# A change to a kernel

A Trainium2 kernel in raw Bass. Each change is traced through the code before it is run; then its result is given, and at the end why.

## The inputs

From the reference program:

~~~python
kernel_name = 'mk_gnn_resnorm_d1_gnn_r32_4e9b6c'
_drawn_inputs = setup_inputs
def setup_inputs(seed: int=0):
    np.random.seed(seed)
    _w = jnp.asarray
    def _rec_inputs():
        import jax
        import jax.numpy as jnp
        _gk = jax.random.key(seed)
        x = -0.000202 + 1 * jax.random.normal(jax.random.fold_in(_gk, 1), (3125, 128), jnp.float32)
        _s = jax.random.randint(jax.random.fold_in(_gk, 2), (25000,), 0, 3125, jnp.int32)
        _d = jax.random.randint(jax.random.fold_in(_gk, 3), (25000,), 0, 3125, jnp.int32)
        _loop = jnp.arange(3125, dtype=jnp.int32)
        src = jnp.concatenate([_s, _d, _loop])
        dst = jnp.concatenate([_d, _s, _loop])
        _o = jnp.argsort(dst, stable=True)
        src = src[_o]
        dst = dst[_o]
        edge_attr_128 = -8.513e-05 + 0.999844 * jax.random.normal(jax.random.fold_in(_gk, 12), (53125, 128), jnp.float32)
        return (x, src, dst, edge_attr_128)
    x, src, dst, edge_attr_128 = _rec_inputs()
    def _L0_gnn_setup():
        import jax, jax.numpy as jnp
        import numpy as np
        N_NODES = 50000
        N_EDGES = 20000
        EMB = 128
        BN_EPS = 1e-05
        key = jax.random.key(seed)
        ks = jax.random.split(key, 8)
        node_feat = jax.random.normal(ks[0], (N_NODES, EMB), dtype=jnp.float32)
        edge_feat = jax.random.normal(ks[1], (N_EDGES, EMB), dtype=jnp.float32)
        src = jax.random.randint(ks[2], (N_EDGES,), 0, N_NODES, dtype=jnp.int64)
        dst = jax.random.randint(ks[3], (N_EDGES,), 0, N_NODES, dtype=jnp.int64)
        eps = jnp.zeros((1,), dtype=jnp.float32)
        W1 = jax.random.normal(ks[4], (EMB, 2 * EMB), dtype=jnp.float32) * (1.0 / np.sqrt(EMB))
        b1 = jnp.zeros((2 * EMB,), dtype=jnp.float32)
        gamma = jnp.ones((2 * EMB,), dtype=jnp.float32)
        beta = jnp.zeros((2 * EMB,), dtype=jnp.float32)
        W2 = jax.random.normal(ks[5], (2 * EMB, EMB), dtype=jnp.float32) * (1.0 / np.sqrt(2 * EMB))
        b2 = jnp.zeros((EMB,), dtype=jnp.float32)
        return {'node_feat': node_feat, 'edge_feat': edge_feat, 'src': src, 'dst': dst, 'eps': eps, 'W1': W1, 'b1': b1, 'gamma': gamma, 'beta': beta, 'W2': W2, 'b2': b2}
    _L0_gnn_all = _L0_gnn_setup()
    _L0_gnn_in = {k: v for k, v in _L0_gnn_all.items() if k in ('eps', 'W1', 'b1', 'gamma', 'beta', 'W2', 'b2')}
    del _L0_gnn_all
    return {'x': x, 'src': src, 'dst': dst, 'edge_attr_128': edge_attr_128, 'L0_gnn_eps': _L0_gnn_in['eps'], 'L0_gnn_W1': _L0_gnn_in['W1'], 'L0_gnn_b1': _L0_gnn_in['b1'], 'L0_gnn_gamma': _L0_gnn_in['gamma'], 'L0_gnn_beta': _L0_gnn_in['beta'], 'L0_gnn_W2': _L0_gnn_in['W2'], 'L0_gnn_b2': _L0_gnn_in['b2']}
def setup_inputs(seed=0):
    import zlib
    import numpy as np
    out = dict(_drawn_inputs(seed))
    spreads = {'L0_gnn_b1': (0.0, 0.1),
     'L0_gnn_gamma': (1.0, 0.2),
     'L0_gnn_beta': (0.0, 0.1),
     'L0_gnn_b2': (0.0, 0.1)}
    factors = {}
    for name, (base, spread) in spreads.items():
        noise = np.random.default_rng([zlib.crc32(name.encode()), seed]).standard_normal(out[name].shape)
        drawn = base * np.exp(spread * noise) if base else spread * noise
        out[name] = jnp.asarray(drawn.astype(out[name].dtype))
    for name, factor in factors.items():
        out[name] = (out[name] * factor).astype(out[name].dtype)
    return out
~~~

## The kernel

This version passes the check below. Parts that the changes do not touch are left out, as marked.

~~~python
from contextlib import ExitStack
import concourse.bass as bass
from concourse import mybir
ALU = mybir.AluOpType
ACT = mybir.ActivationFunctionType
AX_X = mybir.AxisListType.X
F32 = mybir.dt.float32
F16 = mybir.dt.float16
BF16 = mybir.dt.bfloat16
I32 = mybir.dt.int32
U32 = mybir.dt.uint32
P = 128
BANK = 512
LN_EPS = 1e-5
BN_EPS = 1e-5
ROWS = 2
GROUP = P * ROWS
WIN = 20
CHUNK = 3
STEPS_A = 11
ORDER = "CGCGCGCCGCGCGCCG"
A_C = ORDER.count("C")
A_G = ORDER.count("G")
HALF = 4
B_G = 5
RING = 4
RING_C = 3
SPARE = 120
PAD = 8192
PARTS = 3
def gnn_layer(nc, x, src, dst, edge, eps, w1, b1, gamma, beta, w2, b2, out):
    N, D = x.shape
    E = src.shape[0]
    H = w1.shape[1]
    HH = H // P
    NT = -(-N // P)
    NL = N - (NT - 1) * P
    NB = -(-N // BANK)
    Q = -(-E // (2 * GROUP))
    QW = 2 * GROUP
    QL = E - (Q - 1) * QW
    G = 2 * Q
    GL = E - (G - 1) * GROUP
    T = G * ROWS
    GC = STEPS_A * A_C
    STEPS_B = NT // B_G
    GF = A_G
    CHUNKS = A_C // CHUNK
    STEP_W = A_C + A_G
    WA = GF
    WB = WA + STEPS_A * STEP_W
    CB = 2 * -(-(GC * GROUP * N // E + SPARE // 2 + WIN) // 8)
    CNT = 4 * CB
    KEYS = NT * WIN
    HJ = 2 * ROWS
    assert D == P and H == HH * P and GL > 0 and Q <= P and 4 * Q <= BANK and QW - QL <= GL
    assert NT % B_G == 0 and WB + NT == G and KEYS <= BANK and CB <= BANK and NT == 4 * (NB - 1) + 1
    assert A_C == CHUNKS * CHUNK and A_C % RING_C == 0 and STEP_W % RING == 0 and HALF < B_G <= A_G
    place_c = [p for p in range(STEP_W) if ORDER[p] == "C"]
    place_g = [p for p in range(STEP_W) if ORDER[p] == "G"]
    def halves(n):
        return (0, HALF), (HALF, n)
    def width(b):
        return min(BANK, N - b * BANK)
    def rows_of(t):
        return NL if t == NT - 1 else P
    x_main = x[0:(NT - 1) * P, :].rearrange("(t p) d -> p t d", p=P)
    out_v = out[0:(NT - 1) * P, :].rearrange("(t p) d -> p t d", p=P)
    with ExitStack() as ctx:
        def sb(name, shape, dt=F32):
            return ctx.enter_context(nc.sbuf_tensor(name, shape, dt))
        def sem(name):
            return ctx.enter_context(nc.semaphore(name))
        big = sb("big", [P, NT * CNT // 2])
        at = [0]
        def part(n):
            v = big[:, at[0]:at[0] + n]
            at[0] += n
            assert at[0] <= NT * CNT // 2
            return v
        cnt = big[:, :].bitcast(F16).rearrange("p (t n) -> p t n", t=NT)
        cnt32 = big[:, :].rearrange("p (t n) -> p t n", t=NT)
        hT = part(HH * N).rearrange("p (h n) -> p h n", h=HH)
        yN = part(NT * D).rearrange("p (t d) -> p t d", d=D)
        oN = part(NT * D).rearrange("p (t d) -> p t d", d=D)
        hit_all = part(NB * BANK).rearrange("p (b n) -> p b n", b=NB)
        msg = part(ROWS * D).rearrange("p (j d) -> p j d", d=D)
        at[0] = 0
        srcf, dstf, dstm, keyf, lof = (part(QW)[0:Q, :] for _ in range(5))
        hiq, loq = (part(QW)[0:Q, :].bitcast(I32) for _ in range(2))
        xr = part(NT * D).rearrange("p (t d) -> p t d", d=D)
        at[0] = 0
        xN = sb("xN", [P, NT, D])
        xp = sb("xp", [P, NT, PARTS, D], BF16)
        aggT = sb("aggT", [P, N + WIN])
        w1_sb = sb("w1_sb", [P, H])
        w2_sb = sb("w2_sb", [P, HH, D])
        col = sb("col", [P, 3, HH])
        row = sb("row", [1, D + 1])
        ones = sb("ones", [P, P])
        zeros = sb("zeros", [P, P])
        diff = sb("diff", [P, P])
        ident = sb("ident", [P, P])
        iota_w = sb("iota_w", [P, HALF * ROWS, WIN])
        iota_k = sb("iota_k", [P, KEYS], F16)
        iota_b = sb("iota_b", [P, BANK])
        b2e = sb("b2e", [P, D + 1])
# ... lines 108 to 112 left out
        high = sb("high", [P, G])
        lowi = sb("lowi", [P, G], I32)
        gaps = sb("gaps", [P, 3, G])
        most = sb("most", [P, 4])
# ... lines 117 to 119 left out
        dcol = sb("dcol", [P, Q, HJ])
        rel = sb("rel", [P, T + 2 * B_G])
        key = sb("key", [P, T])
        nlo = sb("nlo", [P, Q, HJ])
        srci = sb("srci", [P, Q, HJ], I32)
        idx = sb("idx", [P, 2, HALF * ROWS], I32)
        ebuf = sb("ebuf", [P, CHUNKS, CHUNK, ROWS * D])
        erest = sb("erest", [P, CHUNKS, CHUNK, ROWS * D])
        elast = sb("elast", [P, CHUNKS, CHUNK, ROWS * D], BF16)
        egat = sb("egat", [P, A_G, ROWS * D])
        grow = sb("grow", [P, ROWS, D])
        hit = sb("hit", [P, CHUNKS, CHUNK * ROWS, WIN], BF16)
        hit_f = sb("hit_f", [P, A_G, ROWS, WIN])
        hit_k = sb("hit_k", [P, RING_C, ROWS, KEYS], F16)
        far = sb("far", [P, ROWS, P], F16)
        hit_l = sb("hit_l", [P, RING_C, ROWS, P], F16)
        bst = sb("bst", [P, HH, NB, 6])
        bag = sb("bag", [P, HH, 2])
# ... lines 138 to 150 left out
        ps = ctx.enter_context(nc.psum_tensor("ps", [P, 8, BANK], F32))
        SUMS = RING
# ... lines 153 to 182 left out
        s_hg = sem("s_hg")
# ... lines 184 to 186 left out
        s_cw = sem("s_cw")
        s_cc = sem("s_cc")
# ... lines 189 to 224 left out
        def upper(v):
            return v.bitcast(BF16).rearrange("p (c two) -> p c two", two=2)[:, :, 1]
# ... lines 227 to 234 left out
        def _(sp):
# ... lines 236 to 244 left out
                def group(g):
                    sp.dma_start(ebuf[:, 0, 0, :], edge_g[:, g, :]).then_inc(s_ge, 16)
# ... lines 247 to 254 left out
            with sp.Else():
                def chunk(c, a):
                    sp.dma_start(ebuf[:, a, :, :], edge_g[:, bass.ds(c * CHUNK, CHUNK), :]).then_inc(s_edge[a], 16)
                def slot(g, k):
                    sp.dma_start(egat[:, k, :], edge_g[:, bass.ds(g, 1), :].rearrange("p a c -> p (a c)")
                                 ).then_inc(s_eg[k], 16)
# ... lines 261 to 268 left out
                with sp.Fori(1, STEPS_A) as i:
                    for w in range(STEP_W):
                        if ORDER[w] == "G":
                            k = place_g.index(w)
                            sp.wait_ge(s_win, i * STEP_W + (WA - STEP_W + w + 1))
                            slot(i * A_G + (g0 + k), k)
                        elif place_c.index(w) % CHUNK == CHUNK - 1:
                            a = place_c.index(w) // CHUNK
                            sp.wait_ge(s_win, i * STEP_W + (WA - STEP_W + w + 1))
                            chunk(i * CHUNKS + a, a)
                gb = g0 + STEPS_A * A_G
                for k in range(B_G):
                    sp.wait_ge(s_win, WB - STEP_W + place_g[k] + 1)
                    slot(gb + k, k)
                with sp.Fori(1, STEPS_B - 1) as i:
                    for k in range(B_G):
                        sp.wait_ge(s_win, i * B_G + (WB - B_G + k + 1))
                        slot(i * B_G + (gb + k), k)
                for k in range(B_G - 1):
                    sp.wait_ge(s_win, G - 2 * B_G + k + 1)
                    slot(G - B_G + k, k)
                sp.wait_ge(s_win, G - B_G)
                sp.dma_start(egat[tail_r:tail_r + 1, B_G - 1, 0:D], tail_1).then_inc(s_tail, 16)
                sp.dma_start(egat[0:tail_r, B_G - 1, :], tail_v).then_inc(s_tail, 16)
                sp.wait_ge(s_tail, 32)
                sp.sem_inc(s_eg[B_G - 1], 16)
        @block.gpsimd
        def _(pool):
# ... lines 297 to 306 left out
            pool.wait_ge(s_flag, 1)
            flag = pool.value_load(wide[0:1, 0:1], min_val=0, max_val=1)
            src_c = srci[:, :, :].rearrange("p q k -> p (q k)")
            def gather(to, ix, op=ALU.bypass):
                pool.sem_inc(s_go, 1)
                return nc.gpsimd.indirect_dma_start(to, None, x[:, :], bass.IndirectOffsetOnAxis(ap=ix, axis=0),
                                                    compute_op=op)
            with pool.If(flag != 0):
                with pool.Fori(0, G) as g:
                    pool.wait_ge(s_gm, g * 2)
                    nc.gpsimd.tensor_copy(idx[:, 0, 0:ROWS], src_c[:, bass.ds(g * ROWS, ROWS)]).then_inc(s_gx, 1)
                    pool.wait_ge(s_gx, g + 1)
                    for j in range(ROWS):
                        gather(grow[:, j, :], idx[:, 0, j:j + 1]).then_inc(s_gg, 16)
                    pool.wait_ge(s_gg, g * 32 + 32)
            with pool.Else():
                def stage(g, a, n, count):
                    nc.gpsimd.tensor_copy(idx[:, a, 0:n * ROWS], src_c[:, bass.ds(g * ROWS, n * ROWS)]).then_inc(s_ix, 1)
                    pool.wait_ge(s_ix, count)
                def rows(a, k, loaded):
                    pool.wait_ge(s_eg[k], loaded)
                    for j in range(ROWS):
                        n = (k - a * HALF) * ROWS + j
                        gather(egat[:, k, j * D:(j + 1) * D], idx[:, a, n:n + 1], ALU.add).then_inc(s_gat[k], 16)
                def landed(k, done):
                    pool.wait_ge(s_gat[k], done * 16 * ROWS)
                for a, (k0, k1) in enumerate(halves(GF)):
                    stage(GC + k0, a, k1 - k0, a + 1)
                for a, (k0, k1) in enumerate(halves(GF)):
                    for k in range(k0, k1):
                        rows(a, k, 16)
                g0 = GC + GF
                with pool.Fori(1, STEPS_A + 1) as i:
                    for a, (k0, k1) in enumerate(halves(A_G)):
                        for k in range(k0, k1):
                            landed(k, i)
                        stage(i * A_G + (g0 - A_G + k0), a, k1 - k0, i * 2 + (a + 1))
                        for k in range(k0, k1):
                            rows(a, k, i * 16 + 16)
                for k in range(B_G, A_G):
                    landed(k, 1 + STEPS_A)
                gb = g0 + STEPS_A * A_G
                with pool.Fori(1 + STEPS_A, 1 + STEPS_A + STEPS_B) as i:
                    for a, (k0, k1) in enumerate(halves(B_G)):
                        for k in range(k0, k1):
                            landed(k, i)
                        stage(i * B_G + (gb - (1 + STEPS_A) * B_G + k0), a, k1 - k0, i * 2 + (a + 1))
                        for k in range(k0, k1):
                            rows(a, k, i * 16 + 16)
            pool.wait_ge(s_xt, NB)
            pool.wait_ge(s_xp, 1)
            pool.wait_ge(s_xr, 1)
            pool.wait_ge(s_e1, 2)
            nc.gpsimd.tensor_tensor(xN[:, :, :], xN[:, :, :], b2e[:, 0:D].unsqueeze(1).to_broadcast([P, NT, D]),
                                    ALU.add).then_inc(s_xb, 1)
        @block.scalar
        def _(act):
            act.dma_start(xN[:, 0:NT - 1, :], x_main).then_inc(s_x, 16)
            act.wait_ge(s_xz, 1)
            act.dma_start(xN[0:NL, NT - 1, :], x[(NT - 1) * P:N, :]).then_inc(s_x, 16)
            act.dma_start(row[0:1, 0:D], b2.unsqueeze(0)).then_inc(s_w, 16)
            act.dma_start(row[0:1, D:D + 1], eps.unsqueeze(0)).then_inc(s_w, 16)
            act.dma_start(w1_sb[:, :], w1).then_inc(s_w, 16)
            act.dma_start(w2_sb[:, :, :], w2.rearrange("(h p) d -> p h d", p=P)).then_inc(s_w, 16)
            for k, v in enumerate((b1, gamma, beta)):
                act.dma_start(col[:, k, :], v.rearrange("(h p) -> p h", p=P),
                              allow_slow_non_contiguous=True).then_inc(s_w, 16)
            act.wait_ge(s_cst, 2)
            nc.scalar.activation(warm[0:1, 0:1], ones[0:1, 0:1], ACT.Sqrt).then_inc(s_r0, 1)
            act.wait_ge(s_e1, 2)
            for b in range(NB):
                act.wait_ge(s_xt, b + 1)
                nc.scalar.activation(aggT[:, b * BANK:b * BANK + width(b)], ps[:, b % 2, 0:width(b)], ACT.Copy,
                                     scale=b2e[:, D:D + 1]).then_inc(s_xs, 1)
            act.wait_ge(s_flag, 1)
            flag = act.value_load(wide[0:1, 0:1], min_val=0, max_val=1)
            with act.If(flag == 0):
                def places(c, r, made):
                    for j in range(ROWS):
                        if j == 0:
                            act.wait_ge(s_hl, made)
                        last = nc.scalar.activation(far[:, j, :], iota_k[:, 0:P], ACT.Abs,
                                                    bias=nlo_c[:, bass.ds(c * ROWS + j, 1)])
                    last.then_inc(s_far, 1)
                    act.wait_ge(s_far, made)
                    nc.scalar.activation(hit_l[:, r, :, :], far[:, :, :], ACT.Relu, bias=ones[:, 0:1],
                                         scale=-1.0).then_inc(s_hl, 1)
                nc.scalar.activation(xp[:, :, 0, :], hi_x, ACT.Copy).then_inc(s_xp, 1)
                act.wait_ge(s_xr, 1)
                nc.scalar.activation(xp[:, :, 1, :], hi_r, ACT.Copy).then_inc(s_xp, 1)
                nlo_c = nlo[:, :, :].rearrange("p q k -> p (q k)")
                act.wait_ge(s_rel, 5)
                for c in range(RING_C - 1):
                    places(c, c, c + 1)
                with act.Fori(0, STEPS_A) as i:
                    for m in range(A_C):
                        c_next = i * A_C + (m + RING_C - 1)
                        act.wait_ge(s_cw, i * A_C + (m + RING_C))
                        places(c_next, (m + RING_C - 1) % RING_C, i * A_C + (m + RING_C))
                        first = act.value_load(lowi[0:1, bass.ds(i * A_C + m, 1)], min_val=0, max_val=CNT - WIN)
                        act.wait_ge(s_cw, i * A_C + (m + 1 + RING_C))
                        act.wait_ge(s_cc, i * A_C + (m + 1))
                        nc.scalar.activation(cnt[:, :, bass.ds(first + 1, WIN - 1)],
                                             ps[:, m % RING_C, 0:KEYS].rearrange("p (t n) -> p t n", n=WIN)[:, :, 1:WIN],
                                             ACT.Copy).then_inc(s_cc, 1)
            for b in range(NB):
                for h in range(HH):
                    n = b * HH + h
                    act.wait_ge(s_h, n + 1)
                    nc.scalar.activation(hT[:, h, b * BANK:b * BANK + width(b)], ps[:, n % 4, 0:width(b)],
                                         ACT.Identity, bias=col[:, 0, h:h + 1]).then_inc(s_hd, 1)
            act.wait_ge(s_bn, HH)
            nc.scalar.activation(sd[:, :], bag[:, :, 1], ACT.Sqrt, bias=epsc[:, 0:1]).then_inc(s_sd, 1)
            act.wait_ge(s_sc, 4)
            for b in range(NB):
                hb = hT[:, 0, b * BANK:b * BANK + width(b)]
                nc.scalar.activation(hb, hb, ACT.Relu, scale=scl[:, 0:1], bias=sft[:, 0:1]).then_inc(s_ra, 1)
            for b in range(NB):
                t0, t1 = 4 * b, min(4 * b + 4, NT)
                r = rows_of(t1 - 1)
                act.wait_ge(s_lg, t1)
                nc.scalar.activation(lsd[0:r, t0:t1], lag[0:r, t0:t1, 1], ACT.Sqrt,
                                     bias=epsc[0:r, 1:2]).then_inc(s_ls, 1)
                act.wait_ge(s_ln, b + 1)
                for t in range(t0, t1):
                    nc.scalar.activation(oN[0:r, t, :], yN[0:r, t, :], ACT.Identity, scale=lrs[0:r, t:t + 1],
                                         bias=lnb[0:r, t:t + 1]).then_inc(s_o, 1)
                act.wait_ge(s_o, t1)
                if t1 < NT:
                    act.dma_start(out_v[:, t0:t1, :], oN[:, t0:t1, :]).then_inc(s_out, 16)
                else:
                    act.dma_start(out[(NT - 1) * P:N, :], oN[0:NL, NT - 1, :]).then_inc(s_out, 16)
            act.wait_ge(s_out, 16 * NB)
        @block.tensor
        def _(pe):
            pe.wait_ge(s_cst, 2)
            pe.wait_ge(s_endd, 4)
            nc.tensor.matmul(ps[:, 2, 0:4 * Q], ones[0:Q, :], endd[:, :, :].rearrange("q k r -> q (k r)"),
                             start=True, stop=True).then_inc(s_bc, 1)
            pe.wait_ge(s_id, 1)
            for n, (a, need, count) in enumerate(((srcf, s_qs, 2), (dstm, s_q, 3), (keyf, s_q, 4), (lof, s_qs, 5))):
                pe.wait_ge(need, count)
                v = a.rearrange("q (h p j) -> q h j p", h=2, j=ROWS)
                for k in range(HJ):
                    last = nc.tensor.transpose(ps[:, 3 + n, k * Q:(k + 1) * Q], v[:, k // ROWS, k % ROWS, :],
                                               ident[0:Q, 0:Q])
                last.then_inc(s_turn, 1)
            pe.wait_ge(s_w, 112)
            nc.tensor.matmul(ps[:, 7, 0:D + 1], ones[0:1, :], row[0:1, :], start=True, stop=True).then_inc(s_b2e, 1)
            pe.wait_ge(s_x, 32)
            for b in range(NB):
                if b >= 2:
                    pe.wait_ge(s_xs, b - 1)
                for t in range(4 * b, min(4 * b + 4, NT)):
                    r = rows_of(t)
                    k = (t - 4 * b) * P
                    last = nc.tensor.transpose(ps[:, b % 2, k:k + r], xN[0:r, t, :], ident[0:r, 0:r])
                last.then_inc(s_xt, 1)
            pe.wait_ge(s_flag, 1)
            flag = pe.value_load(wide[0:1, 0:1], min_val=0, max_val=1)
            pe.wait_ge(s_xs, NB)
            pe.wait_ge(s_gz, 1)
            pe.wait_ge(s_rel, 5)
            with pe.If(flag != 0):
                pe.wait_ge(s_cst, 5)
                for b in range(NB):
                    last = nc.tensor.matmul(ps[:, b, :], zeros[:, :], iota_b[:, :], start=True, stop=False,
                                            skip_group_check=True)
                last.then_inc(s_gp, 1)
                with pe.Fori(0, G) as g:
                    for j in range(ROWS):
                        pe.wait_ge(s_gh, g * ROWS + j + 1)
                        for b in range(NB):
                            last = nc.tensor.matmul(ps[:, b, :], msg[:, j, :], hit_all[:, b, :], start=False,
                                                    stop=False, skip_group_check=True)
                        last.then_inc(s_gp, 1)
                for b in range(NB):
                    last = nc.tensor.matmul(ps[:, b, :], zeros[:, :], iota_b[:, :], start=False, stop=True,
                                            skip_group_check=True)
                last.then_inc(s_gp, 1)
                pe.wait_ge(s_agg, NB)
            with pe.Else():
                def edge_parts(v, rows_e, rest, last_part, h, start, stop):
                    for n, e in enumerate((upper(rows_e), upper(rest), last_part)):
                        last = nc.tensor.matmul(v, e, h, start=(start and n == 0), stop=(stop and n == 2))
                    return last
                def gathered(w, bank, k, landed):
                    pe.wait_ge(s_acc, w + 1)
                    pe.wait_ge(s_gat[k], landed)
                    for j in range(ROWS):
                        last = nc.tensor.matmul(ps[:, SUMS + bank, 0:WIN], egat[:, k, j * D:(j + 1) * D],
                                                hit_f[:, k, j, :], start=(j == 0), stop=(j == ROWS - 1))
                    last.then_inc(s_win, 1)
                for k in range(GF):
                    if k % HALF == 0:
                        pe.wait_ge(s_hg, k // HALF + 1)
                    gathered(k, k % RING, k, 16 * ROWS)
                with pe.Fori(0, STEPS_A) as i:
                    for w in range(STEP_W):
                        n = i * STEP_W + (WA + w)
                        bank = (WA + w) % RING
                        if ORDER[w] == "G":
                            k = place_g.index(w)
                            if k % HALF == 0:
                                pe.wait_ge(s_hg, i * 2 + (k // HALF + 3))
                            gathered(n, bank, k, i * (16 * ROWS) + 2 * 16 * ROWS)
                            continue
# ... lines 514 to 528 left out
                        last.then_inc(s_win, 1)
                        pe.wait_ge(s_hk, i * A_C + (m + 1))
                        pe.wait_ge(s_hl, i * A_C + (m + 2))
                        pe.wait_ge(s_ca, i * A_C + (m + 1))
                        for j in range(ROWS):
                            last = nc.tensor.matmul(ps[:, m % RING_C, 0:KEYS], hit_l[:, m % RING_C, j, :],
                                                    hit_k[:, m % RING_C, j, :], start=(j == 0), stop=(j == ROWS - 1))
                        last.then_inc(s_cw, 1)
                pe.wait_ge(s_xp, PARTS)
                pe.wait_ge(s_ca, GC + RING_C)
                for b in range(4):
                    nc.tensor.matmul(ps[:, b, 0:CB], zeros[:, 0:P].bitcast(BF16)[:, 0:P], cnt[:, 0, b * CB:(b + 1) * CB],
                                     start=True, stop=False, skip_group_check=True)
                with pe.Fori(0, STEPS_B) as i:
                    for k in range(B_G):
# ... lines 544 to 549 left out
                        if k % HALF == 0:
                            pe.wait_ge(s_hg, i * 2 + (2 * STEPS_A + k // HALF + 3))
                        pe.wait_ge(s_acc, i * B_G + (WB + k + RING))
                        gathered(i * B_G + (WB + k), k % RING, k, i * (16 * ROWS) + (2 + STEPS_A) * 16 * ROWS)
                for b in range(4):
                    last = nc.tensor.matmul(ps[:, b, 0:CB], zeros[:, 0:P].bitcast(BF16)[:, 0:P], cnt[:, 0, b * CB:(b + 1) * CB],
                                            start=False, stop=True, skip_group_check=True)
                last.then_inc(s_cw, 1)
                pe.wait_ge(s_agg, NB)
            for b in range(NB):
# ... lines 560 to 581 left out
        def _(dve):
# ... lines 583 to 585 left out
            nc.vector.tensor_scalar(ident[:, :], diff[:, :], 0.0, None, ALU.is_equal).then_inc(s_id, 1)
            nc.vector.memset(rel[:, T:T + 2 * B_G], -1.0).then_inc(s_rel, 1)
            nc.vector.memset(epsc[:, 0:1], BN_EPS).then_inc(s_id, 1)
            nc.vector.memset(epsc[:, 1:2], LN_EPS).then_inc(s_id, 1)
            nc.vector.memset(aggT[:, N:N + WIN], 0.0).then_inc(s_id, 1)
            dve.wait_ge(s_idx, 48)
            nc.vector.tensor_copy(dstf, dstq[:, :]).then_inc(s_q, 1)
# ... lines 593 to 613 left out
            dve.wait_ge(s_low, 2)
            nc.vector.tensor_copy(lowi[:, :], low[:, :]).then_inc(s_lowi, 1)
            nc.vector.tensor_tensor(gaps[:, 0, :], high[:, :], low[:, :], ALU.subtract).then_inc(s_low, 1)
            nc.vector.tensor_tensor(gaps[:, 1, 0:G - 1], low[:, 1:G], high[:, 0:G - 1], ALU.subtract).then_inc(s_low, 1)
# ... lines 618 to 634 left out
            dve.wait_ge(s_turn, 1)
            nc.vector.tensor_copy(srci[:, :, :], ps[:, 3, 0:T].rearrange("p (k q) -> p q k", q=Q)).then_inc(s_rel, 1)
            dve.wait_ge(s_rel, 2)
            dve.wait_ge(s_bad, 9)
# ... lines 639 to 648 left out
            dve.wait_ge(s_turn, 2)
            nc.vector.tensor_copy(dcol[:, :, :], ps[:, 4, 0:T].rearrange("p (k q) -> p q k", q=Q)).then_inc(s_dc, 1)
            dve.wait_ge(s_dc, 1)
            nc.vector.tensor_tensor(rel[:, 0:T].rearrange("p (g j) -> p g j", j=ROWS),
# ... lines 653 to 655 left out
            key_v = key[:, :].rearrange("p (q k) -> p q k", k=HJ)
            nc.vector.tensor_copy(key_v, ps[:, 5, 0:T].rearrange("p (k q) -> p q k", q=Q)).then_inc(s_dc, 1)
            dve.wait_ge(s_dc, 2)
            key_v = key[:, :].rearrange("p (g j) -> p g j", j=ROWS)
# ... lines 660 to 663 left out
            dve.wait_ge(s_b2e, 1)
            nc.vector.tensor_copy(b2e[:, :], ps[:, 7, 0:D + 1]).then_inc(s_e1, 1)
            dve.wait_ge(s_e1, 1)
            nc.vector.tensor_scalar(b2e[:, D:D + 1], b2e[:, D:D + 1], 1.0, None, ALU.add).then_inc(s_e1, 1)
# ... lines 668 to 670 left out
            dve.wait_ge(s_x, 32)
            flag = dve.value_load(wide[0:1, 0:1], min_val=0, max_val=1)
            with dve.If(flag != 0):
                dc = dcol[:, :, :].rearrange("p q k -> p (q k)")
                with dve.Fori(0, G) as g:
                    dve.wait_ge(s_ge, g * 16 + 16)
                    dve.wait_ge(s_gg, g * 32 + 32)
                    for j in range(ROWS):
# ... lines 679 to 681 left out
                        for b in range(NB):
                            last = nc.vector.tensor_scalar(hit_all[:, b, :], iota_b[:, :], float(b * BANK),
                                                           dc[:, bass.ds(g * ROWS + j, 1)], ALU.add, ALU.is_equal)
                        dve.wait_ge(s_gm, g * ROWS + (j + 1))
                        last.then_inc(s_gh, 1)
                dve.wait_ge(s_gp, G * ROWS + 2)
                for b in range(NB):
                    v = aggT[:, b * BANK:b * BANK + width(b)]
                    nc.vector.tensor_tensor(v, v, ps[:, b, 0:width(b)], ALU.add).then_inc(s_agg, 1)
            with dve.Else():
                def hits(g, to, n):
                    r = rel[:, bass.ds(g * ROWS, n * ROWS)]
                    return nc.vector.tensor_tensor(to, iota_w[:, 0:n * ROWS, :],
                                                   r.unsqueeze(2).to_broadcast([P, n * ROWS, WIN]), ALU.is_equal)
                def hits_c(c, a):
                    hits(c * CHUNK, hit[:, a, :, :], CHUNK).then_inc(s_hc, 1)
                def hits_g(g, half, n):
                    k0, k1 = halves(n)[half]
                    hits(g + k0, hit_f[:, k0:k1, :, :].rearrange("p k j n -> p (k j) n"), k1 - k0).then_inc(s_hg, 1)
                def hits_k(c, r):
                    for j in range(ROWS):
                        last = nc.vector.tensor_scalar(hit_k[:, r, j, :], iota_k[:, :], key[:, bass.ds(c * ROWS + j, 1)],
                                                       None, ALU.is_equal)
                    last.then_inc(s_hk, 1)
                def flat(v):
                    return v.rearrange("p k d -> p (k d)")
                def rest_c(a, landed):
                    dve.wait_ge(s_edge[a], landed)
                    e = flat(ebuf[:, a, :, :])
                    nc.vector.tensor_tensor(flat(erest[:, a, :, :]), e, upper(e), ALU.subtract).then_inc(s_er, 1)
                def last_c(a, made):
                    e = flat(erest[:, a, :, :])
                    dve.wait_ge(s_er, made)
                    nc.vector.tensor_tensor(flat(elast[:, a, :, :]), e, upper(e), ALU.subtract).then_inc(s_ec, 1)
                def add_window(w, bank, g, most_v=N - 1):
                    first = dve.value_load(lowi[0:1, bass.ds(g, 1)], min_val=0, max_val=most_v)
                    dve.wait_ge(s_win, w + 1)
                    dve.wait_ge(s_acc, w + RING)
                    v = aggT[:, bass.ds(first, WIN)]
                    nc.vector.tensor_tensor(v, v, ps[:, SUMS + bank, 0:WIN], ALU.add).then_inc(s_acc, 1)
                    return first
                def add_first(c, r, first):
                    dve.wait_ge(s_cc, c + 2)
                    v = cnt[:, :, bass.ds(first, 1)]
                    nc.vector.tensor_tensor(v, v, ps[:, r, 0:KEYS].rearrange("p (t n) -> p t n", n=WIN)[:, :, 0:1],
                                            ALU.add).then_inc(s_ca, 1)
                g0 = GC + GF
                gb = g0 + STEPS_A * A_G
                nc.vector.memset(tick[:, 1:2], 0.0).then_inc(s_acc, RING)
                for half in range(2):
                    hits_g(GC, half, GF)
                nc.vector.tensor_tensor(xr, xN[:, :, :], hi_x, ALU.subtract).then_inc(s_xr, 1)
                dve.wait_ge(s_xr, 1)
                nc.vector.tensor_tensor(xp[:, :, 2, :], xr, hi_r, ALU.subtract).then_inc(s_xp, 1)
                for k in range(HALF):
                    add_window(k, k % RING, GC + k)
                rest_c(0, 16)
                hits_c(0, 0)
                last_c(0, 1)
                hits_g(g0, 0, A_G)
                nc.vector.memset(tick[:, 3:4], 0.0).then_inc(s_cc, 1)
                nc.vector.memset(tick[:, 0:1], 0.0).then_inc(s_hl, 1)
                for c in range(2):
                    hits_k(c, c)
                dve.wait_ge(s_xp, PARTS)
                nc.vector.memset(cnt32[:, :, 0:1], 0.0).then_inc(s_ca, RING_C)
                nc.vector.memset(cnt32[:, :, (CNT - SPARE) // 2:CNT // 2], 0.0).then_inc(s_cw, RING_C)
                for k in range(HALF, GF):
                    add_window(k, k % RING, GC + k)
                hits_g(g0, 1, A_G)
                def step_a(i, last_step):
                    firsts = []
                    for w in range(STEP_W):
                        n = i * STEP_W + (WA + w)
                        bank = (WA + w) % RING
                        if ORDER[w] == "G":
                            k = place_g.index(w)
                            add_window(n, bank, i * A_G + (g0 + k))
                            if k == HALF - 1:
                                hits_g(i * A_G + (g0 + A_G), 0, A_G)
                            if k == A_G - 1:
                                hits_g(i * A_G + (g0 + A_G), 1, A_G)
                            continue
                        m = place_c.index(w)
                        dve.wait_ge(s_cw, i * A_C + (m + RING_C))
                        hits_k(i * A_C + (m + 2), (m + 2) % RING_C)
                        firsts.append(add_window(n, bank, i * A_C + m, CNT - WIN))
                        if m >= 1:
                            add_first(i * A_C + (m - 1), (m - 1) % RING_C, firsts[m - 1])
                        a = m // CHUNK + 1
                        c = i * CHUNKS + a
                        if last_step and a == CHUNKS:
                            continue
                        if m % CHUNK == 0:
                            rest_c(a % CHUNKS, i * 16 + 16 * (1 + a // CHUNKS))
                        if m % CHUNK == 1:
                            last_c(a % CHUNKS, c + 1)
                            hits_c(c, a % CHUNKS)
                    add_first(i * A_C + (A_C - 1), (A_C - 1) % RING_C, firsts[A_C - 1])
                with dve.Fori(0, STEPS_A - 1) as i:
                    step_a(i, False)
                step_a(STEPS_A - 1, True)
                with dve.Fori(0, STEPS_B) as i:
                    for k in range(B_G):
                        add_window(i * B_G + (WB + k), k % RING, i * B_G + (gb + k))
                        if k == HALF - 1:
                            hits_g(i * B_G + (gb + B_G), 0, B_G)
                        if k == B_G - 1:
                            hits_g(i * B_G + (gb + B_G), 1, B_G)
                dve.wait_ge(s_acc, G + RING)
                dve.wait_ge(s_cw, GC + RING_C + 1)
                ready = 0
                for b in range(4):
                    v = aggT[:, b * CB:(b + 1) * CB]
                    last = nc.vector.tensor_tensor(v, v, ps[:, b, 0:CB], ALU.add)
                    blocks = NB if b == 3 else (b + 1) * CB // BANK
                    if blocks > ready:
                        last.then_inc(s_agg, blocks - ready)
                        ready = blocks
            for b in range(NB):
                for h in range(HH):
                    dve.wait_ge(s_hd, b * HH + h + 1)
                    nc.vector.bn_stats(bst[:, h, b, :], hT[:, h, b * BANK:b * BANK + width(b)]).then_inc(s_bst, 1)
            dve.wait_ge(s_bst, NB * HH)
            for h in range(HH):
                nc.vector.bn_aggr(bag[:, h, :], bst[:, h, :, :].rearrange("p b s -> p (b s)")).then_inc(s_bn, 1)
            dve.wait_ge(s_sd, 1)
            nc.vector.reciprocal(rsd[:, :], sd[:, :]).then_inc(s_sc, 1)
            dve.wait_ge(s_sc, 1)
            nc.vector.tensor_tensor(scl[:, :], rsd[:, :], col[:, 1, :], ALU.mult).then_inc(s_sc, 1)
            dve.wait_ge(s_sc, 2)
            nc.vector.tensor_tensor(ms[:, :], bag[:, :, 0], scl[:, :], ALU.mult).then_inc(s_sc, 1)
            dve.wait_ge(s_sc, 3)
            nc.vector.tensor_tensor(sft[:, :], col[:, 2, :], ms[:, :], ALU.subtract).then_inc(s_sc, 1)
            dve.wait_ge(s_sc, 4)
            for b in range(NB):
                r = rl[:, b % 2, 0:width(b)]
                hb = hT[:, 1, b * BANK:b * BANK + width(b)]
                if b >= 2:
                    dve.wait_ge(s_rv, b - 1)
                nc.vector.tensor_scalar(r, hb, scl[:, 1:2], sft[:, 1:2], ALU.mult, ALU.add).then_inc(s_rt, 1)
                dve.wait_ge(s_rt, b + 1)
                nc.vector.tensor_scalar(hb, r, 0.0, None, ALU.max).then_inc(s_rv, 1)
            dve.wait_ge(s_xb, 1)
            for b in range(NB):
                t0, t1 = 4 * b, min(4 * b + 4, NT)
                r = rows_of(t1 - 1)
                dve.wait_ge(s_y, b + 1)
                nc.vector.tensor_tensor(yN[0:r, t0:t1, :], ps[0:r, b % 4, 0:(t1 - t0) * D].rearrange("p (t d) -> p t d", d=D),
                                        xN[0:r, t0:t1, :], ALU.add).then_inc(s_yc, 1)
                dve.wait_ge(s_yc, b + 1)
# ... lines 833 to 844 left out
_INS = ["x", "src", "dst", "edge_attr_128", "L0_gnn_eps", "L0_gnn_W1", "L0_gnn_b1", "L0_gnn_gamma",
        "L0_gnn_beta", "L0_gnn_W2", "L0_gnn_b2"]
def kernel(**inputs):
# ... lines 848 to 853 left out
    for name in _INS:
        a = _np.ascontiguousarray(inputs[name])
        arrays[f"in_{name}_dram"] = a
        args.append(nc.dram_tensor(f"in_{name}_dram", a.shape, _mybir.dt.from_np(a.dtype), kind="ExternalInput").ap())
    out = nc.dram_tensor("out_0_dram", tuple(inputs["x"].shape), _mybir.dt.float32, kind="ExternalOutput").ap()
# ... lines 859 to 862 left out
~~~

## The check

Each version is built for the chip and then run in the instruction-level simulator with its race detector on. The run must end, and the outputs must be finite and agree with the reference within bounds. A version can fail by a data race, a semaphore race, a deadlock, NaN or inf, wrong values, a read of memory that it has not written, or a refusal by the build. The simulator fills memory that was never written with NaN and refuses most reads of bytes that still belong to an earlier tile.

## Change 1, to the kernel above

~~~diff
--- before.py
+++ after.py
@@ -18,7 +18,8 @@
 WIN = 20
 CHUNK = 3
 STEPS_A = 11
-ORDER = "CGCGCGCCGCGCGCCG"
+ORDER = "CGCGCCGCGCCGCCGG"
+LAG = 2
 A_C = ORDER.count("C")
 A_G = ORDER.count("G")
 HALF = 4
@@ -56,6 +57,7 @@
     assert D == P and H == HH * P and GL > 0 and Q <= P and 4 * Q <= BANK and QW - QL <= GL
     assert NT % B_G == 0 and WB + NT == G and KEYS <= BANK and CB <= BANK and NT == 4 * (NB - 1) + 1
     assert A_C == CHUNKS * CHUNK and A_C % RING_C == 0 and STEP_W % RING == 0 and HALF < B_G <= A_G
+    assert ORDER[-LAG:] == "G" * LAG
     place_c = [p for p in range(STEP_W) if ORDER[p] == "C"]
     place_g = [p for p in range(STEP_W) if ORDER[p] == "G"]
     def halves(n):
@@ -391,6 +393,13 @@
                     act.wait_ge(s_far, made)
                     nc.scalar.activation(hit_l[:, r, :, :], far[:, :, :], ACT.Relu, bias=ones[:, 0:1],
                                          scale=-1.0).then_inc(s_hl, 1)
+                def store(i, m):
+                    first = act.value_load(lowi[0:1, bass.ds(i * A_C + m, 1)], min_val=0, max_val=CNT - WIN)
+                    act.wait_ge(s_cw, i * A_C + (m + 1 + RING_C))
+                    act.wait_ge(s_cc, i * A_C + (m + 1))
+                    nc.scalar.activation(cnt[:, :, bass.ds(first + 1, WIN - 1)],
+                                         ps[:, m % RING_C, 0:KEYS].rearrange("p (t n) -> p t n", n=WIN)[:, :, 1:WIN],
+                                         ACT.Copy).then_inc(s_cc, 1)
                 nc.scalar.activation(xp[:, :, 0, :], hi_x, ACT.Copy).then_inc(s_xp, 1)
                 act.wait_ge(s_xr, 1)
                 nc.scalar.activation(xp[:, :, 1, :], hi_r, ACT.Copy).then_inc(s_xp, 1)
@@ -400,15 +409,11 @@
                     places(c, c, c + 1)
                 with act.Fori(0, STEPS_A) as i:
                     for m in range(A_C):
-                        c_next = i * A_C + (m + RING_C - 1)
+                        if m >= 1:
+                            store(i, m - 1)
                         act.wait_ge(s_cw, i * A_C + (m + RING_C))
-                        places(c_next, (m + RING_C - 1) % RING_C, i * A_C + (m + RING_C))
-                        first = act.value_load(lowi[0:1, bass.ds(i * A_C + m, 1)], min_val=0, max_val=CNT - WIN)
-                        act.wait_ge(s_cw, i * A_C + (m + 1 + RING_C))
-                        act.wait_ge(s_cc, i * A_C + (m + 1))
-                        nc.scalar.activation(cnt[:, :, bass.ds(first + 1, WIN - 1)],
-                                             ps[:, m % RING_C, 0:KEYS].rearrange("p (t n) -> p t n", n=WIN)[:, :, 1:WIN],
-                                             ACT.Copy).then_inc(s_cc, 1)
+                        places(i * A_C + (m + RING_C - 1), (m + RING_C - 1) % RING_C, i * A_C + (m + RING_C))
+                    store(i, A_C - 1)
             for b in range(NB):
                 for h in range(HH):
                     n = b * HH + h
@@ -746,28 +751,36 @@
                 dve.wait_ge(s_xp, PARTS)
                 nc.vector.memset(cnt32[:, :, 0:1], 0.0).then_inc(s_ca, RING_C)
                 nc.vector.memset(cnt32[:, :, (CNT - SPARE) // 2:CNT // 2], 0.0).then_inc(s_cw, RING_C)
-                for k in range(HALF, GF):
+                for k in range(HALF, GF - LAG):
                     add_window(k, k % RING, GC + k)
-                hits_g(g0, 1, A_G)
+                def add_late(i, w, firsts):
+                    n, bank = i * STEP_W + (WA + w), (WA + w) % RING
+                    if ORDER[w] == "G":
+                        k = place_g.index(w % STEP_W)
+                        add_window(n, bank, i * A_G + (g0 + k - (A_G if w < 0 else 0)))
+                    else:
+                        m = place_c.index(w)
+                        firsts[m] = add_window(n, bank, i * A_C + m, CNT - WIN)
                 def step_a(i, last_step):
-                    firsts = []
+                    firsts = {}
                     for w in range(STEP_W):
-                        n = i * STEP_W + (WA + w)
-                        bank = (WA + w) % RING
+                        if ORDER[w] == "C":
+                            m = place_c.index(w)
+                            dve.wait_ge(s_cw, i * A_C + (m + RING_C))
+                            hits_k(i * A_C + (m + 2), (m + 2) % RING_C)
+                        add_late(i, w - LAG, firsts)
+                        if w == LAG:
+                            hits_g(i * A_G + g0, 1, A_G)
                         if ORDER[w] == "G":
                             k = place_g.index(w)
-                            add_window(n, bank, i * A_G + (g0 + k))
-                            if k == HALF - 1:
+                            if k == HALF and not last_step:
                                 hits_g(i * A_G + (g0 + A_G), 0, A_G)
-                            if k == A_G - 1:
-                                hits_g(i * A_G + (g0 + A_G), 1, A_G)
+                            if w >= STEP_W - LAG:
+                                m = A_C + w - STEP_W
+                                add_first(i * A_C + m, m % RING_C, firsts[m])
                             continue
-                        m = place_c.index(w)
-                        dve.wait_ge(s_cw, i * A_C + (m + RING_C))
-                        hits_k(i * A_C + (m + 2), (m + 2) % RING_C)
-                        firsts.append(add_window(n, bank, i * A_C + m, CNT - WIN))
-                        if m >= 1:
-                            add_first(i * A_C + (m - 1), (m - 1) % RING_C, firsts[m - 1])
+                        if m >= LAG:
+                            add_first(i * A_C + (m - LAG), (m - LAG) % RING_C, firsts[m - LAG])
                         a = m // CHUNK + 1
                         c = i * CHUNKS + a
                         if last_step and a == CHUNKS:
@@ -777,10 +790,13 @@
                         if m % CHUNK == 1:
                             last_c(a % CHUNKS, c + 1)
                             hits_c(c, a % CHUNKS)
-                    add_first(i * A_C + (A_C - 1), (A_C - 1) % RING_C, firsts[A_C - 1])
                 with dve.Fori(0, STEPS_A - 1) as i:
                     step_a(i, False)
                 step_a(STEPS_A - 1, True)
+                for w in range(STEP_W - LAG, STEP_W):
+                    add_late(STEPS_A - 1, w, {})
+                for half in range(2):
+                    hits_g(gb, half, B_G)
                 with dve.Fori(0, STEPS_B) as i:
                     for k in range(B_G):
                         add_window(i * B_G + (WB + k), k % RING, i * B_G + (gb + k))
~~~

### Trace

1. The diff, hunk by hunk.
 - `ORDER` becomes "CGCGCCGCGCCGCCGG", and `LAG = 2` is new.
 - An assert on the tail of `ORDER`.
 - A scalar-engine helper `store(i, m)`: reads `lowi` and PSUM bank m%3, writes `cnt`, uses `s_cw` and `s_cc`.
 - The scalar loop: `store(i, m - 1)` before `places`, and `store(i, A_C - 1)` at the end.
 - The vector prologue: windows `range(HALF, GF - LAG)`; `hits_g(g0, 1, A_G)` is gone.
 - `add_late`, and `step_a` rebuilt: `hits_k` first, window w-2, moved `hits_g`, `add_first` two chunks late.
 - The vector epilogue: windows 14 and 15 of the last step, then `hits_g(gb, half, B_G)` twice.

2. Constants. C stands at 0,2,4,5,7,9,10,12,13 (9) and G at 1,3,6,8,11,14,15 (7). So A_C=9, A_G=GF=7, STEP_W=16, CHUNKS=3, WA=7, WB=7+176=183. With E=53125, Q=104 and G=208; WB+25=208 holds. `ORDER[-2:]` is "GG". GC=99, g0=106, gb=183.

3. Are all windows added once, in order, from the right group and bank? The prologue adds 0..3, then `range(4, 5)` adds 4. Step 0, w=0: `add_late(0, -2)` gives n=5, bank 5%4=1, `place_g.index(14)`=5, group 106+5-7=104=GC+5. w=1 gives n=6, bank 2, group 105. w=2 gives n=7, m=0. w=15 gives n=20, m=8. Step 1, w=0: n=21, bank 1, group 7+104=111, which is step 0's k=5; the tensor engine used (7+14)%4=1. The last step's tail gives n=181 and 182, groups 181 and 182. The B loop starts at 183. `dve.wait_ge(s_acc, w + RING)` therefore meets consecutive w, each released by the vector engine's previous add.

4. Can the tensor engine starve on `s_acc`? The printed `gathered` waits for `w + 1`, with a base of 4, so window n needs window n-4 added. The vector engine adds n-4 in slot n-2. Before that it waits on `s_cw` only for a chunk strictly before slot n-2, and on `s_win` for n-4. Both lie before window n in tensor-engine order. The C window's own wait is partly left out, but it lies in unchanged lines. No cycle arises from the two-slot lag in a ring of four.

5. Count ring. Chunk c on the tensor engine waits for `s_ca` c+1 with base 3, hence `add_first(c-3)`. The vector engine issues `add_first(c-3)` in the slot of chunk c-1. That slot needs chunk c-2's `s_cw` and store c-3, so chunk c is not awaited. In the tail, slot 14 runs `add_first(7)` and slot 15 runs `add_first(8)`; their chunks sit at slots 12 and 13. Step i+1's chunk 0 needs `add_first` of m=6, issued at slot 13. Each step issues 0..8 once, so `s_ca` reaches 102, as `pe.wait_ge(s_ca, GC + RING_C)` wants.

6. Is `firsts[m - LAG]` filled when read? m=2 (slot 4) reads firsts[0], set in slot 2. m=3 (slot 5) reads firsts[1], set in slot 4. m=4 (slot 7) reads firsts[2], set in slot 6. m=8 (slot 13) reads firsts[6], set in slot 12. firsts[7] is set in slot 14 and firsts[8] in slot 15, each just before its use. No key is missing.

7. Scalar engine. `store(c)` waits for `s_cw` c+4 (chunk c done) and `s_cc` c+1 (store c-1 done). `places(m+2)` waits for chunk m-1, whose `hit_l` slot it reuses. Chunk 2 needs `s_hl` 4: base 1, two prologue places, and the m=0 place, which has no store before it. Placement of chunk c now sits behind store c-3, which needs only chunk c-3. Store 98 runs after the m=8 trip of step 10. No deadlock, and `far` still waits for `s_hl`.

8. Do late `add_first` calls race with stores that run further ahead? `add_first(c)` waits for `s_cc` c+2, so store c is finished; its column first_c may have been written by store c-1, also finished. Stores c+1 and c+2 write from first+1 of later groups, strictly above first_c because sorted group starts do not fall. The bytes differ. In PSUM, bank c%3 is read by scalar and then vector in order, and chunk c+3 waits for `s_ca`. The Trainium skill's PSUM page makes two engines in one bank and quadrant at once a collision; here the other engines are in other banks of the three.

9. `hit_f` half 1 (k=4..6). It is now written at w==2, after `add_late(i, 0, ...)`, so `s_win` has proved the previous k=4,5,6 windows done (n=4..6 for step 0). `s_hg`: 2 from GF, 3 from the prologue half 0, 4 at step 0's slot 2. The tensor engine wants i*2+4 at k=4, slot 11: 4. Closed.

10. `hit_f` half 0 is written at k==HALF, slot 11, after `add_late(9)`; k=3's window is slot 8, proved in slot 10. It brings `s_hg` to 2i+5, exactly the next step's k=0 target. Step 5: half 1 makes 14, half 0 makes 15, and step 6 wants 15. At the end: 3 + 11 + 10 = 24; the two epilogue calls make 26, against B targets 25 and 26. They follow windows 181 and 182, so all slots are free. B trip 0 then adds 27 and 28 for trip 1.

11. `hit_k`: `hits_k(m + 2)` overwrites slot (m-1)%3 behind the `s_cw` wait for chunk m-1; running it before the window add removes no needed wait. Chunk 2 is supplied in slot 0.

12. Edge buffers. `rest_c(1)` is in slot 0, `rest_c(2)` in slot 5, `rest_c(0)` in slot 10. `erest[:, 0]` was last read by windows at slots 0,2,4; slot 4's add ran in slot 6. `erest[:, 2]` was read up to slot 13 of the previous step, added in slot 15. `erest[:, 1]` was last read at slot 9 of the previous step, added in slot 11. `hits_c` and `last_c` follow in slots 2, 7 and 12, before windows 5, 10 and the next step's 0. `rest_c(0)` in slot 10 waits for a load gated on window 4, so there is no cycle.

13. Loads take positions from `place_g` and `place_c` symbolically. Each `slot` waits for the same position of the previous step, and the gather counts do not depend on the order. In B, `s_acc` at least 187 needs windows up to 182, which the epilogue adds. The initial loads (261 to 268) are left out and unedited.

14. Operands keep their engines; no tensor grows. `firsts` still holds nine values per step, as the old list did.

15. The riskiest new access is the `hit_f` half-1 write moved to slot 2; the `s_win` waits inside `add_late` for n=5 and 6 close it. Next comes the two-late `add_first`, closed by `s_cc` and `s_ca`. All counts meet their targets; the forecast is a pass.

Verdict before the run: it passes the check (chance of passing: 91 in 100).

### Result

The version passed the check.

## Why change 1 passed

A near version failed with a data race:

~~~text
RaceCondition: Single-core race (core 0)
WRITE(hit_f) without proper synchronization with prior op READ(hit_f) which is PE instruction #56, but this WRITE is only synchronized with PE instructions through #55.
Prior Instruction I-1337 :  PE Matmult wait:S[s_gat6]>=32 out=[dt.float32@ps_set+3072:[[4096, 128], [1, 20]]] in=[dt.float32@hit_f_set+240:[[280, 128], [1, 20]], dt.float32@egat_set+1536:[[1792, 128], [1, 128]]] start_tensor_calc=True stop_tensor_calc=False tile_size=(128, 128) tile_position=(0, 0) 
[cut]
~~~

From that version to this one:

~~~diff
--- before.py
+++ after.py
@@ -770,4 +770,6 @@
                             hits_k(i * A_C + (m + 2), (m + 2) % RING_C)
                         add_late(i, w - LAG, firsts)
+                        if w == LAG:
+                            hits_g(i * A_G + g0, 1, A_G)
                         if ORDER[w] == "G":
                             k = place_g.index(w)
@@ -780,6 +782,4 @@
                         if m >= LAG:
                             add_first(i * A_C + (m - LAG), (m - LAG) % RING_C, firsts[m - LAG])
-                        if m == 0:
-                            hits_g(i * A_G + g0, 1, A_G)
                         a = m // CHUNK + 1
                         c = i * CHUNKS + a
~~~

The place that could most easily break is the rewrite of the upper half of `hit_f`, k=4..6. The window lag lets windows n=5 and n=6 cross from the prologue into `step_a`. Their PE matmuls still read `hit_f` at k=5 and k=6 there.

The keeping lines are `if w == LAG:` and `hits_g(i * A_G + g0, 1, A_G)`, placed after `add_late(i, w - LAG, firsts)`. By slot 2 the vector engine has passed `dve.wait_ge(s_win, w + 1)` for n=5, 6 and 7. In step i these are 16i+5, 16i+6 and 16i+7, so k=6 has been read before it is overwritten.

The near version ran the same call under `if m == 0:`, which is slot 0. Only n=5 had been awaited there (`s_win` at 6), and n=6 was open. The message fits. The prior read waits `s_gat6>=32`, the prologue's count for k=6. Its offset 240 is 6·2·20, the start of k=6, j=0. The write is ordered only through PE #55, and the read is #56.

The deciding rule comes from the message and the code: a write on one engine needs a wait that covers the other engine's last read. The two calls of `hits_g` after `step_a(STEPS_A - 1, True)` likewise follow windows 181 and 182.

On a chip. No chip run of this version is shown, and a pass in the simulator leaves that open.

The trace in hindsight. The forecast was right. Step 9 decided it, and step 15 named the same write as the riskiest. The run of the near version confirms that this placement matters.

Step 7 has one false word: "Placement of chunk c now sits behind store c-3". The old loop already ran places(2), store 0, places(3), store 1, so the placement of chunk c stood behind store c-3 before too. The scalar rewrite keeps the whole order, with store 98 last in both.

The recounts of steps 2, 3, 5, 6, 10, 11 and 12 agree with the code. Step 4 leans on the left-out wait of the C windows, and step 13 on the left-out initial loads. The pass settles both for the checker only.

To carry over. When a software lag moves the waits that prove reads finished, recheck each buffer rewrite that relied on them. It must come after the wait for the last delayed reader, including readers carried over a loop edge.
